# A change to a kernel

A Trainium2 kernel in Tile for eight cores. Each change is traced through the code before it is run; then its result is given, and at the end why.

## The inputs

From the reference program:

~~~python
kernel_name = 'mk_macaron_d1_jaxref_r8_ca2da3'
_drawn_inputs = setup_float32
def setup_float32(seed: int=0):
    np.random.seed(seed)
    _w = jnp.asarray
    def _L0_attn_setup():
        import jax, jax.numpy as jnp
        import numpy as np
        HEADS = 16
        def _split_heads(t, h):
            b, y, hd = t.shape
            d = hd // h
            return t.reshape(b, y, h, d).transpose(0, 2, 1, 3).reshape(b * h, y, d)
        def _merge_heads(t, b, h):
            bh, y, d = t.shape
            return t.reshape(b, h, y, d).transpose(0, 2, 1, 3).reshape(b, y, h * d)
        key = jax.random.key(0)
        ks = jax.random.split(key, 5)
        B, S, D = (8, 512, 128)
        scale = 1.0 / np.sqrt(D)
        x = jax.random.normal(ks[0], (B, S, D), dtype=jnp.float32)
        Wq = jax.random.normal(ks[1], (D, D), dtype=jnp.float32) * scale
        Wk = jax.random.normal(ks[2], (D, D), dtype=jnp.float32) * scale
        Wv = jax.random.normal(ks[3], (D, D), dtype=jnp.float32) * scale
        Wo = jax.random.normal(ks[4], (D, D), dtype=jnp.float32) * scale
        return {'x': x, 'Wq': Wq, 'Wk': Wk, 'Wv': Wv, 'Wo': Wo}
    _L0_attn_in = _L0_attn_setup()
    def _L0_ffn_setup():
        import jax, jax.numpy as jnp
        import numpy as np
        B, S, DIM = (4, 256, 128)
        E, K, HID = (8, 2, 512)
        key = jax.random.key(0)
        ks = jax.random.split(key, 8)
        init = lambda k, sh: jax.random.normal(k, sh, jnp.float32) * 0.02
        return {'x': jax.random.normal(ks[0], (B, S, DIM), jnp.float32), 'gate_w': init(ks[1], (DIM, E)), 'gate_b': jnp.zeros((E,), jnp.float32), 'w1': init(ks[2], (E, DIM, HID)), 'b1': jnp.zeros((E, HID), jnp.float32), 'w2': init(ks[3], (E, HID, DIM)), 'b2': jnp.zeros((E, DIM), jnp.float32), 'ws1': init(ks[4], (DIM, HID)), 'bs1': jnp.zeros((HID,), jnp.float32), 'ws2': init(ks[5], (HID, DIM)), 'bs2': jnp.zeros((DIM,), jnp.float32)}
    _L0_ffn_in = _L0_ffn_setup()
    _d = {'L0_attn_x': _L0_attn_in['x'], 'L0_attn_Wq': _L0_attn_in['Wq'], 'L0_attn_Wk': _L0_attn_in['Wk'], 'L0_attn_Wv': _L0_attn_in['Wv'], 'L0_attn_Wo': _L0_attn_in['Wo'], 'L0_ffn_gate_w': _L0_ffn_in['gate_w'], 'L0_ffn_gate_b': _L0_ffn_in['gate_b'], 'L0_ffn_w1': _L0_ffn_in['w1'], 'L0_ffn_b1': _L0_ffn_in['b1'], 'L0_ffn_w2': _L0_ffn_in['w2'], 'L0_ffn_b2': _L0_ffn_in['b2'], 'L0_ffn_ws1': _L0_ffn_in['ws1'], 'L0_ffn_bs1': _L0_ffn_in['bs1'], 'L0_ffn_ws2': _L0_ffn_in['ws2'], 'L0_ffn_bs2': _L0_ffn_in['bs2']}
    _x0 = _d['L0_attn_x']
    _d['L0_attn_x'] = jax.random.normal(jax.random.fold_in(jax.random.key(0), 1), (32, 256, 128), dtype=_x0.dtype)
    del _x0
    return _d
def setup_float32(seed=0):
    import zlib
    import numpy as np
    out = dict(_drawn_inputs(seed))
    spreads = {'L0_ffn_gate_b': (0.0, 0.1),
     'L0_ffn_b1': (0.0, 0.416),
     'L0_ffn_b2': (0.0, 0.1),
     'L0_ffn_bs1': (0.0, 0.317),
     'L0_ffn_bs2': (0.0, 0.1)}
    factors = {}
    for name, (base, spread) in spreads.items():
        noise = np.random.default_rng([zlib.crc32(name.encode()), seed]).standard_normal(out[name].shape)
        drawn = base * np.exp(spread * noise) if base else spread * noise
        out[name] = jnp.asarray(drawn.astype(out[name].dtype))
    for name, factor in factors.items():
        out[name] = (out[name] * factor).astype(out[name].dtype)
    return out
def setup_inputs():
    return {k: jnp.asarray(v).astype(jnp.bfloat16) for k, v in setup_float32(0).items()}
~~~

## The kernel

This version passes the check below. Lines that stand in the diff are not repeated here, as marked.

~~~python
import numpy as np
import ml_dtypes
from concourse import mybir
F32 = mybir.dt.float32
B16 = mybir.dt.bfloat16
U16 = mybir.dt.uint16
U32 = mybir.dt.uint32
A = mybir.AluOpType
ACTF = mybir.ActivationFunctionType
AX = mybir.AxisListType
ET = mybir.EngineType
EPS = 1e-5
NU = 4
def input_shard_spec():
    return {"L0_attn_x": (("core_a", "core_b", "hbm"), None, None)}
def _consts():
    p = np.arange(128)
    R = np.zeros((128, 32))
    R[p, (127 - p) // 4] = 16.0 ** ((127 - p) % 4)
    iota = np.repeat(np.arange(8)[None, :], 128, 0)
    cen = np.eye(128)
    cen[127, :] = -1.0
# ... lines 23 to 50 stand in the diff
        for k in r:
            if k in self.avail:
                o["ext"] = max(o["ext"], self.avail[k])
            if k in self.writer:
                o["deps"].add(self.writer[k])
            assert k in self.avail or k in self.writer, k
        for k in w:
            o["deps"].update(self.readers.get(k, ()))
            if k in self.writer:
                o["deps"].add(self.writer[k])
        for k in r:
            self.readers.setdefault(k, []).append(o["i"])
        for k in w:
            self.writer[k] = o["i"]
            self.readers[k] = []
        o["deps"].discard(o["i"])
# ... lines 67 to 73 stand in the diff
            for d in o["deps"]:
                succ[d].append(o["i"])
        pend_rel = {}
        for o in ops:
            for k in o["rel"]:
                pend_rel[k] = pend_rel.get(k, 0) + 1
# ... lines 80 to 86 stand in the diff
                for cls, key in o["acq"]:
# ... lines 88 to 113 stand in the diff
            done[i] = (f, eng, o["lat"])
            for k in o["rel"]:
                rel_t[k] = max(rel_t.get(k, (0.0, eng)), (f, eng))
                pend_rel[k] -= 1
# ... lines 118 to 123 stand in the diff
                    ready.add(j)
        assert len(done) == len(ops)
        return max(f for f, _, _ in done.values())
def kernel(tc, ins, outs):
    nc = tc.nc
    x_in = ins["L0_attn_x"]
# ... lines 130 to 137 stand in the diff
        def T(name, shape, dt=B16):
# ... lines 139 to 154 stand in the diff
            DT[0] += cost
# ... lines 156 to 169 stand in the diff
        dma(gb[:], g["gate_b"][:].unsqueeze(0), key="gb")
        W1 = [T(f"W1{h}", [128, 4, 512]) for h in "AB"]
        def ld_w1(h):
            for j in range(4):
                e0, d0 = (j % 2) * 4, 64 * h + (j // 2) * 32
                nr = 31 if h == 1 and j >= 2 else 32
# ... lines 176 to 189 stand in the diff
        def ld_w2(j):
            e0, js = (j % 2) * 4, j // 2
            dma(W2[32 * j:32 * j + 32],
                g["w2"][e0:e0 + 4, js * 256:js * 256 + 256, :].rearrange("e (g m) d -> g e m d", m=8),
                cost=0.8, key="W2")
        b2s = T("b2s", [9, 128])
        dma(b2s[0:8], g["b2"][:, :], key="b2s")
        dma(b2s[8:9], g["bs2"][:].unsqueeze(0), key="b2s")
        ld_w2(0)
        ld_w2(1)
        ld_x(2)
        ld_w2(2)
        ld_w2(3)
        ld_x(3)
# ... lines 204 to 209 stand in the diff
        cen = c16[:, 168:296]
        e127 = c16[0:1, 296:424]
        c32 = c16[:, 424:490].bitcast(F32)
# ... lines 213 to 220 stand in the diff
        XT = per("XT", [128, 256])
        CB = per("CB", [128, 2, 64])
        ghl = T("ghl", [128, 2, 8])
        R127 = T("R127", [128, 8, 512])
        ws1 = T("ws1", [128, 512])
        wT = T("wT", [128, 3, 128])
        BB = T("BB", [128, 2, 128])
# ... lines 228 to 234 stand in the diff
            if e == "A":
# ... lines 236 to 241 stand in the diff
            V.memset(XT[0][96:128], 1.0)
            V.memset(XA[0][64:128], 0.0)
# ... lines 244 to 269 stand in the diff
            PE.matmul(o, e127, gb[:], start=False, stop=True)
        pl.op([("PE", 0.1, 0)], pgate, r=["c16", "gt", "gb"], w=["pgd"], acq=("ms", "pgd"), prio=-20)
        pl.op([("V", 0.07, 0)], lambda e, P: V.tensor_copy(ghl[:, 0, :], P["pgd"][:, 0:8]), r=["pgd"], w=["ghi"], prio=-20)
        pl.op([("V", 0.07, 0)], lambda e, P: V.tensor_tensor(ghl[:, 1, :], P["pgd"][:, 0:8], ghl[:, 0, :], op=A.subtract),
              r=["pgd", "ghi"], w=["ghl"], rel=["pgd"], prio=-20)
        for q in (4, 5, 6, 7, 0, 1, 2, 3):
            pl.op([("PE", 0.43, 0)], lambda e, P, q=q: PE.matmul(P[f"pr{q}"], sel[:, q, :], w127[:], start=True, stop=True),
                  r=["sel", "w127"], w=[f"pr{q}"], acq=("mm", f"pr{q}"), prio=-10)
            pl.op([("A", 0.48, 0), ("V", 0.6, 0.15)], lambda e, P, q=q: copy(e, R127[:, q, :], P[f"pr{q}"]),
# ... lines 279 to 292 stand in the diff
        bbsel = T("bbsel", [9, 192])
# ... lines 294 to 302 stand in the diff
                PE.transpose(P["pwt"].bitcast(B16)[:, i * 128:(i + 1) * 128], wqkvo[:, i, :], ident)
        pl.op([("PE", 0.25, 0)], pwt, r=["wqkvo", "c16"], w=["pwt"], acq=("ms", "pwt"), prio=5)
        pl.op([("A", 0.37, 0)], lambda e, P: ACT.copy(wT[:].rearrange("p b d -> p (b d)"), P["pwt"].bitcast(B16)[:, 0:384]),
              r=["pwt"], w=["wT"], rel=["pwt"], prio=5)
        def layernorm(n, xt, xk, pr):
            st, mv = T("st" + n, [128, 2, 6], F32), T("mv" + n, [128, 2, 2], F32)
            ve, rs, xn = T("ve" + n, [128, 2], F32), T("rs" + n, [128, 2], F32), T("xn" + n, [128, 2, 128])
            for b in range(2):
                pl.op([("V", 0.2, 0)], lambda e, P, b=b: V.bn_stats(st[:, b, :], xt[:, b, :]), r=[xk[b]], w=[f"st{n}{b}"], prio=pr)
            for b in range(2):
                pl.op([("V", 0.075, 0)], lambda e, P, b=b: V.bn_aggr(mv[:, b, :], st[:, b, :]), r=[f"st{n}{b}"], w=[f"mv{n}{b}"], prio=pr)
            pl.op([("V", 0.07, 0)], lambda e, P: V.tensor_scalar(ve[:], mv[:, :, 1], EPS, None, op0=A.add),
                  r=[f"mv{n}0", f"mv{n}1"], w=["ve" + n], prio=pr)
            pl.op([("G", 0.66, 0)], lambda e, P: G_.tensor_tensor(rs[:], ve[:], nhalf[:], op=A.pow),
                  r=["ve" + n, "setup"], w=["rs" + n], prio=pr)
            for b in range(2):
                pl.op([("V", 0.24, 0)], lambda e, P, b=b: V.tensor_scalar(xn[:, b, :], xt[:, b, :], mv[:, b, 0:1], rs[:, b:b + 1],
                                                                         op0=A.subtract, op1=A.mult),
                      r=[xk[b], f"mv{n}{b}", "rs" + n], w=[f"xn{n}{b}"], prio=pr)
            return xn
        def transp(n, xn, pr):
            def f(e, P):
                o = P["pT" + n].bitcast(B16)
                for b in range(2):
                    PE.transpose(o[:, b * 128:(b + 1) * 128], xn[:, b, :], ident)
            pl.op([("PE", 0.16, 0)], f, r=[f"xn{n}0", f"xn{n}1", "c16"], w=["pT" + n], acq=("ms", "pT" + n), prio=pr)
        def prep(n, u, xt, xk, pr):
# ... lines 330 to 336 stand in the diff
            def gate(e, P):
                for b in range(2):
                    for i in range(2):
                        PE.matmul(P["pg" + n][:, b * 8:b * 8 + 8], xT[:, b * 128:(b + 1) * 128], ghl[:, i, :],
                                  start=(i == 0), stop=(i == 1))
            pl.op([("PE", 0.1, 0)], gate, r=[f"xT{u}", "ghl"], w=["pg" + n], acq=("ms", "pg" + n), prio=pr)
            mx, ix = T("mx" + n, [128, 2, 8], F32), T("ix" + n, [128, 2, 8], U32)
            rt, tags = T("rt" + n, [128, 2, 2, 32]), T("tags" + n, [128, 3, 2, 32], U16)
            hs = T("hs" + n, [128, 4, 256])
            def fmax(e, P):
                for b in range(2):
                    V.max(mx[:, b, :], P["pg" + n][:, b * 8:b * 8 + 8])
            def fidx(e, P):
                for b in range(2):
                    V.max_index(ix[:, b, :], mx[:, b, :], P["pg" + n][:, b * 8:b * 8 + 8])
            pl.op([("V", 0.15, 0)], fmax, r=["pg" + n], w=["mx" + n], prio=pr)
            pl.op([("V", 0.16, 0)], fidx, r=["pg" + n, "mx" + n], w=["ix" + n], rel=["pg" + n], prio=pr)
            ixv = ix[:, :, 0:2].rearrange("p b k -> p k b")
            pl.op([("V", 0.2, 0)], lambda e, P: V.tensor_tensor(
                rt[:], Rm.unsqueeze(1).unsqueeze(1).to_broadcast([128, 2, 2, 32]),
                ixv.unsqueeze(3).to_broadcast([128, 2, 2, 32]), op=A.mult), r=["ix" + n, "c16"], w=["rt" + n], prio=pr)
            def tagmm(e, P):
                o = P["pt" + n]
                r2 = rt[:].rearrange("p k b n -> p (k b n)")
                PE.matmul(o[:, 0:128], ones[:, 0, :], r2, start=True, stop=True)
                PE.matmul(o[:, 128:192], ones[:, 1, :], r2[:, 0:64], start=True, stop=False)
# ... lines 363 to 369 stand in the diff
            pl.op([("V", 0.07, 0)], lambda e, P: V.tensor_tensor(d[:], mx[:, :, 0], mx[:, :, 1], op=A.subtract),
                  r=["mx" + n], w=["d" + n], prio=pr + 1)
            pl.op([("A", 0.1, 0)], lambda e, P: ACT.activation(th[:], d[:], ACTF.Tanh, scale=0.5), r=["d" + n], w=["th" + n], prio=pr)
            def fcw(e, P):
                V.tensor_scalar(cw[:, 0, :], th[:], 0.5, 0.5, op0=A.mult, op1=A.add)
                V.tensor_scalar(cw[:, 1, :], th[:], -0.5, 0.5, op0=A.mult, op1=A.add)
            pl.op([("V", 0.14, 0)], fcw, r=["th" + n], w=["cw" + n], prio=pr + 1)
            pl.op([("V", 0.1, 0)], lambda e, P: V.tensor_tensor(
                oh[:], iota8.unsqueeze(1).unsqueeze(1).to_broadcast([128, 2, 2, 8]),
                ixv.unsqueeze(3).to_broadcast([128, 2, 2, 8]), op=A.is_equal), r=["ix" + n, "c16"], w=["oh" + n], prio=pr + 2)
            pl.op([("G", 0.2, 0)], lambda e, P: G_.tensor_tensor(
                ohc[:], oh[:], cw[:].unsqueeze(3).to_broadcast([128, 2, 2, 8]), op=A.mult),
                r=["oh" + n, "cw" + n], w=["ohc" + n], prio=pr + 2)
            pl.op([("G", 0.18, 0)], lambda e, P: G_.tensor_tensor(CB[u][:, :, 0:8], ohc[:, 0], ohc[:, 1], op=A.add),
                  r=["ohc" + n, f"CBi{u}"], w=[f"CB{u}"], prio=pr + 2)
            pl.op([("PE", 0.08, 0)], lambda e, P: PE.transpose(
                P["pc" + n].bitcast(B16)[:, 0:128], CB[u][:].rearrange("p b n -> p (b n)"), ident),
                r=[f"CB{u}", "c16"], w=["pc" + n], acq=("ms", "pc" + n), prio=pr + 2)
            pl.op([("V", 0.13, 0), ("A", 0.2, 0.05)], lambda e, P: copy(e, cT[:], P["pc" + n].bitcast(B16)[:, 0:128]),
                  r=["pc" + n], w=["cT" + n], rel=["pc" + n], prio=pr + 2)
            for c in range(2):
                def sh(e, P, c=c):
                    for i in range(2):
                        PE.matmul(P[f"sh{n}{c}"][:, i * 256:(i + 1) * 256], ws1[:, (2 * c + i) * 128:(2 * c + i + 1) * 128], xT[:],
                                  start=True, stop=True)
                pl.op([("PE", 0.27, 0)], sh, r=[f"xT{u}", "ws1"], w=[f"sh{n}{c}"], acq=("mm", f"sh{n}{c}"), prio=pr + 3)
                pl.op([("A", 0.48, 0)], lambda e, P, c=c: ACT.activation(
                    hs[:, 2 * c:2 * c + 2, :], P[f"sh{n}{c}"].rearrange("p (c t) -> p c t", c=2), ACTF.Gelu),
                    r=[f"sh{n}{c}"], w=[f"hs{n}{c}"], rel=[f"sh{n}{c}"], prio=pr + 3)
            return dict(tags=tags, cw=cw, cT=cT, hs=hs)
        def ffn(n, u, b, D, xt, xk, xo, ok, pr):
            nb = f"{n}{b}"
# ... lines 402 to 413 stand in the diff
                def sc(e, P, k=k):
                    if e == "V":
# ... lines 416 to 432 stand in the diff
            for i in range(2):
                def m2(e, P, i=i):
# ... lines 435 to 447 stand in the diff
            xn = layernorm(n, x1[u], x1k, pr)
            Gb, Ab, Pb, Rb, Mb, xT = (T(t + n, [128, 128]) for t in ("Gb", "Ab", "Pb", "Rb", "Mb", "xTd"))
            xT = T("xTa" + n, [128, 256])
            zm, zc, mz = T("zm" + n, [128, 16, 8], F32), T("zc" + n, [128, 8], F32), T("mz" + n, [128, 1], F32)
            t, den, rd, ez = (T(s + n, [128, 8], F32) for s in ("tz", "den", "rd", "ez"))
            sz, rz = T("sz" + n, [128, 1], F32), T("rz" + n, [128, 1], F32)
            def pe(key, r, f, dur=0.09):
                pl.op([("PE", dur, 0)], f, r=r, w=[key + n], acq=("ms", key + n), prio=pr)
            def ev_(key, dst, wkey):
                pl.op([("V", 0.2, 0), ("A", 0.2, 0.06)], lambda e, P: copy(e, dst[:], P[key + n][:, 0:128]),
                      r=[key + n], w=[wkey + n], rel=[key + n], prio=pr)
            def fG(e, P):
                for s in range(2):
                    PE.matmul(P["pG" + n][:, 0:128], xn[:, s, :], xn[:, s, :], start=(s == 0), stop=(s == 1))
            pe("pG", [f"xn{n}0", f"xn{n}1"], fG, 0.16)
            ev_("pG", Gb, "Gb")
            pe("pA", ["Gb" + n, "wT"], lambda e, P: PE.matmul(P["pA" + n][:, 0:128], Gb[:], wT[:, 0, :], start=True, stop=True))
            ev_("pA", Ab, "Ab")
            pe("pZ", ["Ab" + n, "wT"], lambda e, P: PE.matmul(P["pZ" + n][:, 0:128], wT[:, 1, :], Ab[:], start=True, stop=True))
            pl.op([("V", 0.2, 0)], lambda e, P: V.tensor_tensor(
                zm[:], P["pZ" + n][:, 0:128].rearrange("p (a j) -> p a j", a=16),
                maskS.unsqueeze(2).to_broadcast([128, 16, 8]), op=A.mult), r=["pZ" + n, "c16"], w=["zm" + n], rel=["pZ" + n], prio=pr)
            transp(n, xn, pr + 0.5)
            pl.op([("A", 0.26, 0.0), ("V", 0.2, 0.1)], lambda e, P: copy(e, xT[:], P["pT" + n].bitcast(B16)[:, 0:256]),
                  r=["pT" + n], w=["xTa" + n], rel=["pT" + n], prio=pr + 0.5)
            pl.op([("V", 0.2, 0)], lambda e, P: V.tensor_reduce(zc[:], zm[:].rearrange("p a j -> p j a"), axis=AX.X, op=A.add),
                  r=["zm" + n], w=["zc" + n], prio=pr)
            pl.op([("V", 0.08, 0)], lambda e, P: V.tensor_reduce(mz[:], zc[:], axis=AX.X, op=A.max, negate=True),
                  r=["zc" + n], w=["mz" + n], prio=pr)
            pl.op([("A", 0.19, 0)], lambda e, P: ACT.activation(t[:], zc[:], ACTF.Tanh, bias=mz[:]), r=["zc" + n, "mz" + n], w=["tz" + n], prio=pr)
            pl.op([("V", 0.07, 0)], lambda e, P: V.tensor_scalar(den[:], t[:], -1.0, 1.0, op0=A.mult, op1=A.add),
                  r=["tz" + n], w=["den" + n], prio=pr)
            pl.op([("V", 0.12, 0)], lambda e, P: V.reciprocal(rd[:], den[:]), r=["den" + n], w=["rd" + n], prio=pr)
            pl.op([("V", 0.08, 0)], lambda e, P: V.tensor_scalar(ez[:], rd[:], -0.5, None, op0=A.add, op1=A.add, accum_out=sz[:]),
                  r=["rd" + n], w=["ez" + n], prio=pr)
            pl.op([("V", 0.075, 0)], lambda e, P: V.reciprocal(rz[:], sz[:]), r=["ez" + n], w=["rz" + n], prio=pr)
            pl.op([("V", 0.2, 0)], lambda e, P: V.scalar_tensor_tensor(
                Pb[:].rearrange("p (a j) -> p a j", a=16), ez[:].unsqueeze(1).to_broadcast([128, 16, 8]), rz[:],
                mask1.unsqueeze(2).to_broadcast([128, 16, 8]), op0=A.mult, op1=A.mult),
                r=["ez" + n, "rz" + n, "c16"], w=["Pb" + n], prio=pr)
            pe("pR", ["Pb" + n, "wqkvo"], lambda e, P: PE.matmul(P["pR" + n][:, 0:128], Pb[:], wqkvo[:, 3, :], start=True, stop=True))
            ev_("pR", Rb, "Rb")
            pe("pM", ["Rb" + n, "wT"], lambda e, P: PE.matmul(P["pM" + n][:, 0:128], Rb[:], wT[:, 2, :], start=True, stop=True))
            ev_("pM", Mb, "Mb")
            def fO(e, P):
                for b in range(2):
                    PE.matmul(P["pO" + n][:, b * 128:(b + 1) * 128], xT[:, b * 128:(b + 1) * 128], Mb[:], start=True, stop=True)
            pe("pO", ["xTa" + n, "Mb" + n], fO, 0.16)
            for b in range(2):
                pl.op([("V", 0.2, 0)], lambda e, P, b=b: V.tensor_tensor(
# ... lines 498 to 518 stand in the diff
            xk = [f"x{u}", f"x{u}"]
            x1k, x2k, x3k = ([f"x{i}{u}0", f"x{i}{u}1"] for i in (1, 2, 3))
# ... lines 521 to 534 stand in the diff
~~~

## The check

Each version is built for the chip and then run in the instruction-level simulator with its race detector on. The run must end, and the outputs must be finite and agree with the reference within bounds. A version can fail by a data race, a semaphore race, a deadlock, NaN or inf, wrong values, a read of memory that it has not written, or a refusal by the build. The simulator fills memory that was never written with NaN and refuses most reads of bytes that still belong to an earlier tile. Tile gives a tile its slot at its first write; tiles of one tag take their slots in the order in which the code first writes them, while other ready work may be reordered; a deadlock over slots is found when the kernel is built. The race detector takes semaphore waits and drains, with what follows from them, as order. Queue order serves between TensorE's matmuls and transposes, except in the row-tile case below; on another engine it does not order a compute instruction's write after an earlier compute instruction's read, whatever the distance. It also counts as data races, when nothing orders them, two engines on one PSUM bank and 32-partition quadrant, reads included; two matmuls from different row tiles of one tiling mode into one bank and quadrant; and two Pool instructions in which different Q7 cores both read or both write the same 16 partitions, the cores being counted from each operand's start partition. A wait on an engine's compute instruction covers its earlier compute instructions. Most reads of SBUF or PSUM bytes last written under another tensor's name are refused, padding included.

## Change 1, to the kernel above

~~~diff
--- before.py
+++ after.py
@@ -23,28 +23,31 @@
     cen[127, 127] = 0.0
     e127 = np.zeros((128, 128))
     e127[0, 127] = 1.0
-    k = p[:, None]
-    sel = [(k == 4 * ((p[None, :] // 32) % 2) + q) * 1.0 for q in range(4)]
-    sel += [s * ((p[None, :] != 95) & (p[None, :] != 127)) for s in sel]
-    sel = np.concatenate(sel, 1)[:8].astype(ml_dtypes.bfloat16)
     mask = (p[:, None] // 8 == np.arange(16)[None, :]) * (0.5 / np.sqrt(8.0))
     mask1 = (p[:, None] // 8 == np.arange(16)[None, :]) * 1.0
     off = (((p // 32) % 2) * 8 * 0x1111)[:, None]
     c32 = np.concatenate([off, mask, mask1], 1).astype(np.float32)
     c16 = np.concatenate([np.eye(128), R, iota, cen, e127], 1).astype(ml_dtypes.bfloat16)
     c16 = np.concatenate([c16, c32.view(np.uint16).view(ml_dtypes.bfloat16)], 1)
+    k = p[:8, None]
+    sel = [(k == 4 * ((p[None, :] // 32) % 2) + q) * 1.0 for q in range(4)]
+    sel += [s * ((p[None, :] != 95) & (p[None, :] != 127)) for s in sel]
+    sel = np.concatenate(sel, 1).astype(ml_dtypes.bfloat16)
     return c16, sel
 class Planner:
     XHOP = 0.19
     SHOP = 0.06
+    LOOK = 0.0
     def __init__(self):
+        self.busy = {}
         self.ops, self.writer, self.readers, self.avail, self.slots = [], {}, {}, {}, {}
     def hop(self, a, b):
         return self.XHOP if a != b else 0.0 if a == "PE" else self.SHOP
     def ext(self, key, t):
         self.avail[key] = t
-    def pool(self, cls, aps):
-        self.slots[cls] = [[0.0, "PE", ap] for ap in aps]
+    def banks(self, aps, caps):
+        self.bank = [[0.0, "PE", ap] for ap in aps]
+        self.slots = {cls: [[0.0, "PE", None] for _ in range(n)] for cls, n in caps.items()}
     def op(self, alts, fn, r=(), w=(), acq=None, rel=(), prio=0.0, lat=0.0):
         acq = () if acq is None else [acq] if isinstance(acq, tuple) else acq
         o = dict(i=len(self.ops), alts=alts, fn=fn, acq=acq, rel=rel, prio=prio, lat=lat, deps=set(), ext=0.0)
@@ -67,7 +70,7 @@
         self.ops.append(o)
     def run(self):
         ops = self.ops
-        free, done, held = {}, {}, {}
+        free, done, held, toks = dict(self.busy), {}, {}, {}
         left = [len(o["deps"]) for o in ops]
         succ = [[] for _ in ops]
         for o in ops:
@@ -80,7 +83,7 @@
         rel_t = {}
         ready = {o["i"] for o in ops if not left[o["i"]]}
         while ready:
-            best = None
+            cands = []
             for i in ready:
                 o = ops[i]
                 got = []
@@ -88,26 +91,37 @@
                     cand = [s for s in self.slots[cls] if s[0] is not None]
                     if not cand:
                         break
-                    got.append((key, min(cand, key=lambda s: s[0])))
+                    tok = min(cand, key=lambda s: s[0])
+                    cand = [s for s in self.bank if s[0] is not None]
+                    if not cand:
+                        break
+                    got.append((key, min(cand, key=lambda s: s[0]), tok))
                 if len(got) < len(o["acq"]):
                     continue
+                base = o["ext"]
+                for _, s, k in got:
+                    base = max(base, k[0])
+                best = None
                 for eng, dur, pen in o["alts"]:
-                    t = max(free.get(eng, 0.0), o["ext"])
-                    for _, s in got:
+                    t = max(free.get(eng, 0.0), base)
+                    for _, s, _k in got:
                         t = max(t, s[0] + self.hop(s[1], eng))
                     for d in o["deps"]:
                         f, e, l = done[d]
                         t = max(t, f + l + self.hop(e, eng))
-                    key2 = (t + pen, o["prio"], i)
-                    if best is None or key2 < best[0]:
-                        best = (key2, i, eng, dur, t, got)
-            assert best is not None, "no op can be placed"
-            _, i, eng, dur, t, got = best
+                    if best is None or t + pen < best[0]:
+                        best = (t + pen, t, eng, dur)
+                cands.append((best[1], o["prio"], i, best[2], best[3], got))
+            assert cands, "no op can be placed"
+            first = min(cands)
+            _, _, i, eng, dur, got = min((c for c in cands if c[3] == first[3] and c[0] <= first[0] + self.LOOK), key=lambda c: (c[1], c[0], c[2]))
+            t = next(c[0] for c in cands if c[2] == i)
             o = ops[i]
             ready.discard(i)
-            for k, s in got:
+            for k, s, tok in got:
                 held[k] = s
-                s[0] = None
+                toks[k] = tok
+                s[0] = tok[0] = None
             o["fn"](eng, {k: s[2] for k, s in held.items()})
             f = t + dur
             free[eng] = f
@@ -118,6 +132,7 @@
                 if not pend_rel[k]:
                     s = held.pop(k)
                     s[0], s[1] = rel_t[k]
+                    toks.pop(k)[0] = s[0]
             for j in succ[i]:
                 left[j] -= 1
                 if not left[j]:
@@ -130,8 +145,8 @@
     out = outs[0]
     g = {k.replace("L0_ffn_", "").replace("L0_attn_", ""): v for k, v in ins.items()}
     c16_np, sel_np = _consts()
+    sel_d = nc.inline_tensor(sel_np, name="sel")
     c16_d = nc.inline_tensor(c16_np, name="c16")
-    sel_d = nc.inline_tensor(sel_np, name="sel")
     V, G_, ACT, PE, SP = nc.vector, nc.gpsimd, nc.scalar, nc.tensor, nc.sync
     pl = Planner()
     with tc.sbuf_pool(name="cst", bufs=1) as C, tc.psum_pool(name="ps", bufs=1) as PS:
@@ -139,16 +154,11 @@
             return C.tile(shape, dt, name=name)
         def per(name, shape, dt=B16, n=NU):
             return [T(f"{name}{i}", shape, dt) for i in range(n)]
-        mmb = [PS.tile([128, 512], F32, name=f"mm{i}") for i in range(4)]
-        htb = [PS.tile([128, 8, 128], B16, name=f"ht{i}") for i in range(1)]
-        msb = [PS.tile([128, 2, 256], F32, name=f"msb{i}") for i in range(2)]
-        acb = PS.tile([128, 4, 128], F32, name="accs")
-        pl.pool("mm", [t[:] for t in mmb])
-        pl.pool("ht", [t[:] for t in htb])
-        pl.pool("ms", [msb[i // 2][:, i % 2, :] for i in range(4)])
-        pl.pool("accg", [None])
-        pl.pool("acc", [acb[:, i, :] for i in range(4)])
+        bk = [PS.tile([128, 512], F32, name=f"bk{i}") for i in range(8)]
+        pl.banks([t[:] for t in bk], dict(mm=4, ht=2, ms=3, acc=2))
         xs = per("x", [128, 2, 128])
+        loads = tc.manual_schedule(engines={ET.SP})
+        loads.__enter__()
         DT = [1.5]
         def dma(dst, src, cost=0.37, key=None):
             SP.dma_start(dst, src)
@@ -156,14 +166,19 @@
             if key:
                 pl.ext(key, DT[0] + 0.3)
         def ld_x(u):
-            dma(xs[u][:], x_in[u].rearrange("(p s) d -> p s d", s=2), key=f"x{u}")
+            pat = "(p s) d -> p s d" if u < NU - 1 else "(s p) d -> p s d"
+            dma(xs[u][:], x_in[u].rearrange(pat, s=2), key=f"x{u}")
         ld_x(0)
-        w127 = T("w127", [8, 512])
-        dma(w127[:], g["w1"][:, 127, :], key="w127")
-        sel = T("sels", [8, 8, 128])
-        dma(sel[:], sel_d[:].rearrange("k (q p) -> k q p", q=8), key="sel")
+        w127 = T("w127", [128, 512])
+        sel = T("sels", [128, 8, 128])
+        ones = T("ones", [128, 3, 128])
+        V.memset(ones[:, 0], 1.0)
+        V.memset(w127[:], 0.0)
+        V.memset(sel[:], 0.0)
         c16 = T("c16s", list(c16_np.shape))
         dma(c16[:], c16_d[:], key="c16")
+        dma(w127[0:8], g["w1"][:, 127, :], key="w127")
+        dma(sel[0:8], sel_d[:].rearrange("k (q p) -> k q p", q=8), key="sel")
         gt = T("gt", [128, 8])
         dma(gt[:], g["gate_w"][:, :], key="gt")
         gb = T("gb", [1, 8])
@@ -176,14 +191,13 @@
                 dma(W1[h][32 * j:32 * j + nr], g["w1"][e0:e0 + 4, d0:d0 + nr, :].rearrange("e g n -> g e n"),
                     cost=0.4, key=f"W1{h}")
         ld_w1(1)
-        dma(W1[1][95:96], g["b1"][0:4, :].unsqueeze(0), key="W11")
-        dma(W1[1][127:128], g["b1"][4:8, :].unsqueeze(0), key="W11")
+        dma(W1[1][95:128:32], g["b1"][:, :].rearrange("(e q) n -> e q n", e=2), key="W11")
         ld_w1(0)
+        ld_x(1)
         ws1r = T("ws1r", [128, 512])
         dma(ws1r[:], g["ws1"][:, :], key="ws1r")
         bs1 = T("bs1", [1, 512])
         dma(bs1[:], g["bs1"][:].unsqueeze(0), key="bs1")
-        ld_x(1)
         ws2 = T("ws2", [128, 4, 128])
         dma(ws2[:], g["ws2"][:, :].rearrange("(c p) d -> p c d", c=4), key="ws2")
         W2 = T("W2", [128, 4, 8, 128])
@@ -204,6 +218,7 @@
         wqkvo = T("wqkvo", [128, 4, 128])
         for i, nme in enumerate(["Wq", "Wk", "Wo", "Wv"]):
             dma(wqkvo[:, i, :], g[nme][:, :], key="wqkvo")
+        loads.__exit__(None, None, None)
         ident = c16[:, 0:128]
         Rm = c16[:, 128:160]
         iota8 = c16[:, 160:168]
@@ -213,8 +228,10 @@
         off = c32[:, 0:1]
         maskS = c32[:, 1:17]
         mask1 = c32[:, 17:33]
-        ones = T("ones", [128, 3, 128])
         nhalf = T("nhalf", [128, 2], F32)
+        pl.ext("ones0", 0.3)
+        pl.busy["V"] = 1.1
+        pl.busy["SP"] = 12.5
         wrm = T("wrm", [128, 2])
         XA = per("XA", [128, 256])
         XB = per("XB", [128, 256])
@@ -228,7 +245,7 @@
         x1 = per("x1_", [128, 2, 128], F32)
         x2 = per("x2_", [128, 2, 128], F32)
         x3 = per("x3_", [128, 2, 128])
-        ev = per("ev", [128, 8, 256])
+        ev = per("ev", [128, 8, 256], n=NU - 1) + per("evh", [64, 8, 256], n=2)
         def eng(e):
             return {"V": V, "G": G_, "A": ACT}[e]
         def copy(e, o, i):
@@ -236,6 +253,7 @@
                 ACT.copy(o, i)
             else:
                 eng(e).tensor_copy(o, i)
+        pl.busy["G"] = 1.65
         def setup(e, P):
             V.memset(wrm[:], 0.0)
             V.memset(nhalf[:], -0.5)
@@ -244,26 +262,28 @@
             V.memset(XB[0][0:64], 0.0)
             V.memset(CB[0][:], 0.0)
             V.memset(CB[0][:, :, 8:9], 1.0)
-            V.memset(ones[:, 0:2], 1.0)
+            V.memset(ones[:, 1, 0:64], 1.0)
             V.memset(ones[:, 1, 64:128], 0.0)
             V.memset(ones[:, 2, 0:64], 0.0)
             V.memset(ones[:, 2, 64:128], 1.0)
-        pl.op([("V", 0.9, 0)], setup, w=["setup", "XTi0", "XAi0", "XBi0", "CBi0"], prio=-99)
+        pl.op([("V", 1.0, 0)], setup, w=["setup", "XTi0", "XAi0", "XBi0", "CBi0"], prio=-99)
         def warm(e, P):
             ACT.activation(wrm[:, 1:2], wrm[:, 0:1], ACTF.Gelu)
         pl.op([("A", 1.5, 0)], warm, r=["setup"], prio=-99)
         for u in range(1, NU):
-            def setu(e, P, u=u):
-                G_.memset(XT[u][96:128], 1.0)
-                G_.memset(XA[u][64:128], 0.0)
-                G_.memset(XB[u][0:64], 0.0)
-                G_.memset(CB[u][:], 0.0)
-                G_.memset(CB[u][:, :, 8:9], 1.0)
-            pl.op([("G", 0.9, 0)], setu, w=[f"XTi{u}", f"XAi{u}", f"XBi{u}", f"CBi{u}"], prio=-50 if u < 3 else -2)
-        for i in range(64):
-            pl.op([("PE", 0.108, 0)], lambda e, P, i=i: PE.matmul(
-                P[f"fl{i}"].bitcast(F32).rearrange("p a b -> p (a b)")[:, 0:128], ones[:, 0, :], ones[:, 0, :], start=True, stop=True),
-                r=["setup"], acq=("ht", f"fl{i}"), rel=[f"fl{i}"], prio=1000)
+            alts = [("V", 0.16, 0.02), ("G", 0.26, 0)]
+            pl.ext(f"late{u}", (0.0, 0.0, 9.0, 12.0)[u])
+            pl.op(alts, lambda e, P, u=u: eng(e).memset(XT[u][96:128], 1.0), r=[f"late{u}"], w=[f"XTi{u}"], prio=u - 3)
+            pl.op(alts, lambda e, P, u=u: eng(e).memset(XA[u][64:128], 0.0), r=[f"late{u}"], w=[f"XAi{u}"], prio=u - 3)
+            pl.op(alts, lambda e, P, u=u: eng(e).memset(XB[u][0:64], 0.0), r=[f"late{u}"], w=[f"XBi{u}"], prio=u - 3)
+            def setcb(e, P, u=u):
+                eng(e).memset(CB[u][:], 0.0)
+                eng(e).memset(CB[u][:, :, 8:9], 1.0)
+            pl.op([("V", 0.2, 0.02), ("G", 0.4, 0)], setcb, r=[f"late{u}"], w=[f"CBi{u}"], prio=u - 3)
+        for i in range(100):
+            pl.op([("PE", 0.108 if i < 36 else 0.06, 0)], lambda e, P, i=i: PE.matmul(
+                P[f"fl{i}"][:, 0:128], ones[:, 0, :], ones[:, 0, :], start=True, stop=True),
+                r=["ones0"], acq=("ht", f"fl{i}"), rel=[f"fl{i}"], prio=1000 + i)
         def pgate(e, P):
             o = P["pgd"][:, 0:8]
             PE.matmul(o, cen, gt[:], start=True, stop=False)
@@ -279,14 +299,14 @@
                   r=[f"pr{q}"], w=[f"R{q}"], rel=[f"pr{q}"], prio=-10)
         for h in (1, 0):
             for q in range(4):
-                pl.op([("V", 0.335, 0), ("G", 1.1, 0.3)],
+                pl.op([("V", 0.335, 0), ("G", 1.1, 0.2)],
                       lambda e, P, q=q, h=h: eng(e).tensor_tensor(W1[h][:, q], W1[h][:, q], R127[:, 4 * h + q], op=A.subtract),
                       r=[f"W1{h}", f"R{4 * h + q}"], w=[f"W1{h}{q}"], prio=-8 - h)
         def pws(e, P):
             PE.matmul(P["pws"], cen, ws1r[:], start=True, stop=False)
             PE.matmul(P["pws"], e127, bs1[:], start=False, stop=True)
-        pl.op([("PE", 0.7, 0)], pws, r=["c16", "ws1r", "bs1"], w=["pws"], acq=("mm", "pws"), prio=-7)
-        pl.op([("A", 0.48, 0)], lambda e, P: ACT.copy(ws1[:], P["pws"]), r=["pws"], w=["ws1"], rel=["pws"], prio=-7)
+        pl.op([("PE", 0.7, 0)], pws, r=["c16", "ws1r", "bs1"], w=["pws"], acq=("mm", "pws"), prio=1)
+        pl.op([("A", 0.48, 0)], lambda e, P: ACT.copy(ws1[:], P["pws"]), r=["pws"], w=["ws1"], rel=["pws"], prio=1)
         def pbb(e, P):
             for b in range(2):
                 PE.matmul(P["pbb"][:, b * 128:(b + 1) * 128], bbsel[0:9, 64 - 64 * b:192 - 64 * b], b2s[:], start=True, stop=True)
@@ -294,9 +314,9 @@
         def mkbb(e, P):
             G_.memset(bbsel[:], 0.0)
             G_.tensor_copy(bbsel[:, 64:73], c16[0:9, 0:9])
-        pl.op([("G", 0.3, 0)], mkbb, r=["c16"], w=["bbsel"], prio=2)
+        pl.op([("G", 0.3, 0)], mkbb, r=["c16", "late2"], w=["bbsel"], prio=2)
         pl.op([("PE", 0.2, 0)], pbb, r=["bbsel", "b2s"], w=["pbb"], acq=("ms", "pbb"), prio=0)
-        pl.op([("A", 0.27, 0)], lambda e, P: ACT.copy(BB[:].rearrange("p b d -> p (b d)"), P["pbb"]),
+        pl.op([("A", 0.27, 0)], lambda e, P: ACT.copy(BB[:].rearrange("p b d -> p (b d)"), P["pbb"][:, 0:256]),
               r=["pbb"], w=["BB"], rel=["pbb"], prio=0)
         def pwt(e, P):
             for i in range(3):
@@ -330,7 +350,7 @@
             xn = layernorm(n, xt, xk, pr)
             transp(n, xn, pr)
             xT, xa, xb = XT[u], XA[u], XB[u]
-            pl.op([("V", 0.2, 0)], lambda e, P: V.tensor_copy(xT[0:127], P["pT" + n].bitcast(B16)[0:127, 0:256]),
+            pl.op([("V", 0.2, 0), ("A", 0.27, 0.1)], lambda e, P: copy(e, xT[0:127], P["pT" + n].bitcast(B16)[0:127, 0:256]),
                   r=["pT" + n, f"XTi{u}"], w=[f"xT{u}"], rel=["pT" + n], prio=pr)
             pl.op([("G", 0.34, 0)], lambda e, P: G_.tensor_copy(xa[0:64], xT[0:64]), r=[f"xT{u}", f"XAi{u}"], w=[f"xa{u}"], prio=pr)
             pl.op([("G", 0.34, 0)], lambda e, P: G_.tensor_copy(xb[64:128], xT[64:128]), r=[f"xT{u}", f"XBi{u}"], w=[f"xb{u}"], prio=pr)
@@ -363,7 +383,12 @@
                 PE.matmul(o[:, 128:192], ones[:, 2, :], r2[:, 64:128], start=False, stop=True)
             pl.op([("PE", 0.16, 0)], tagmm, r=["rt" + n, "setup"], w=["pt" + n], acq=("ms", "pt" + n), prio=pr)
             tf = tags[:].rearrange("p k b n -> p (k b n)")
-            pl.op([("V", 0.325, 0)], lambda e, P: V.tensor_scalar(tf, P["pt" + n][:, 0:192], off, None, op0=A.add),
+            def ftag(e, P):
+                if e == "V":
+                    V.tensor_scalar(tf, P["pt" + n][:, 0:192], off, None, op0=A.add)
+                else:
+                    ACT.activation(tf, P["pt" + n][:, 0:192], ACTF.Identity, bias=off)
+            pl.op([("V", 0.325, 0), ("A", 0.3, 0.05)], ftag,
                   r=["pt" + n, "c16"], w=["tags" + n], rel=["pt" + n], prio=pr)
             d, th, cw = T("d" + n, [128, 2], F32), T("th" + n, [128, 2], F32), T("cw" + n, [128, 2, 2], F32)
             oh, ohc, cT = T("oh" + n, [128, 2, 2, 8], F32), T("ohc" + n, [128, 2, 2, 8], F32), T("cT" + n, [128, 128])
@@ -402,12 +427,11 @@
             h, hT = T("h" + nb, [128, 8, 2, 64]), T("hT" + nb, [128, 8, 128])
             tags, cw, sl = D["tags"], D["cw"], slice(b * 128, (b + 1) * 128)
             for k in range(2):
-                def m1a(e, P, k=k):
-                    PE.matmul_sparse(P[f"m{nb}{k}"], XA[u][:, sl], tags[:, k, b, :], W1[0][:], start=True, stop=False)
-                    PE.matmul_sparse(P[f"m{nb}{k}"], XB[u][:, sl], tags[:, k, b, :], W1[1][:], start=False, stop=True)
-                pl.op([("PE", 0.53, 0)], m1a,
-                      r=[f"xa{u}", f"xb{u}", "tags" + n] + [f"W1{i}{q}" for i in range(2) for q in range(4)],
-                      w=[f"m{nb}{k}"], acq=("mm", f"m{nb}{k}"), prio=pr)
+                for i, (X, xk_) in enumerate(((XB, "xb"), (XA, "xa"))):
+                    pl.op([("PE", 0.265, 0)], lambda e, P, k=k, i=i, X=X: PE.matmul_sparse(
+                        P[f"m{nb}{k}"], X[u][:, sl], tags[:, k, b, :], W1[1 - i][:], start=(i == 0), stop=(i == 1)),
+                        r=[f"{xk_}{u}", "tags" + n] + [f"W1{1 - i}{q}" for q in range(4)] + ([f"m{nb}{k}_0"] if i else []),
+                        w=[f"m{nb}{k}"] if i else [f"m{nb}{k}_0"], acq=None if i else ("mm", f"m{nb}{k}"), prio=pr - 0.01 * i)
                 pl.op([("A", 0.48, 0)], lambda e, P, k=k: ACT.activation(
                     h[:, :, k, :], P[f"m{nb}{k}"].rearrange("p (j m) -> p m j", m=8), ACTF.Gelu),
                     r=[f"m{nb}{k}"], w=[f"hg{nb}{k}"], rel=[f"m{nb}{k}"], prio=pr)
@@ -416,17 +440,23 @@
                         V.tensor_scalar(h[:, :, k, :], h[:, :, k, :], cw[:, k, b:b + 1], None, op0=A.mult)
                     else:
                         G_.tensor_scalar(h[:, :, k, :], h[:, :, k, :], cw[:, k, b:b + 1], 1.0, op0=A.mult, op1=A.mult)
-                pl.op([("V", 0.263, 0.35), ("G", 0.66, 0)], sc, r=[f"hg{nb}{k}", "cw" + n], w=[f"h{nb}{k}"], prio=pr)
-            def tr(e, P):
-                for m in range(8):
-                    PE.transpose(P["ht" + nb][:, m, :], h[:, m].rearrange("p k j -> p (k j)"), ident)
-            pl.op([("PE", 0.55, 0)], tr, r=[f"h{nb}0", f"h{nb}1", "c16"], w=["ht" + nb], acq=("ht", "ht" + nb), prio=pr + 0.1)
-            for i in range(2):
-                pl.op([("V", 0.331, 0), ("A", 0.48, 0.1)],
-                      lambda e, P, i=i: copy(e, hT[:, 4 * i:4 * i + 4], P["ht" + nb][:, 4 * i:4 * i + 4]),
-                      r=["ht" + nb], w=[f"hT{nb}{i}"], rel=["ht" + nb], prio=pr)
+                pl.op([("V", 0.263, 0.35), ("G", 0.66, 0)] if n != f"s{NU - 1}" else [("V", 0.263, 0), ("G", 0.66, 0.3)], sc, r=[f"hg{nb}{k}", "cw" + n], w=[f"h{nb}{k}"], prio=pr)
+            if n[0] == "f":
+                pl.op([("SP", 1.2, 0)], lambda e, P: SP.dma_start_transpose(hT[:], h[:].rearrange("p m k j -> p (m k j)")),
+                      r=[f"h{nb}0", f"h{nb}1"], w=[f"hT{nb}0", f"hT{nb}1"], prio=pr, lat=1.5)
+            else:
+                for i in range(2):
+                    hk = f"ht{nb}{i}"
+                    def tr(e, P, i=i, hk=hk):
+                        o = P[hk].bitcast(B16).rearrange("p (m t) -> p m t", m=8)
+                        for m in range(4):
+                            PE.transpose(o[:, m, :], h[:, 4 * i + m].rearrange("p k j -> p (k j)"), ident)
+                    pl.op([("PE", 0.27, 0)], tr, r=[f"h{nb}0", f"h{nb}1", "c16"], w=[hk], acq=("ht", hk), prio=pr + 0.1)
+                    pl.op([("V", 0.331, 0), ("A", 0.48, 0.1)],
+                          lambda e, P, i=i, hk=hk: copy(e, hT[:, 4 * i:4 * i + 4].rearrange("p m t -> p (m t)"), P[hk].bitcast(B16)[:, 0:512]),
+                          r=[hk], w=[f"hT{nb}{i}"], rel=[hk], prio=pr)
             def s2(e, P):
-                o = P["o" + nb]
+                o = P["o" + nb][:, 0:128]
                 for c in range(4):
                     PE.matmul(o, D["hs"][:, c, sl], ws2[:, c, :], start=(c == 0), stop=False)
                 PE.matmul(o, D["cT"][:], BB[:, b, :], start=False, stop=False)
@@ -435,13 +465,13 @@
                     if i == 0:
                         s2(e, P)
                     for m in range(4 * i, 4 * i + 4):
-                        PE.matmul_sparse(P["o" + nb], hT[:, m, :], tags[:, 2, b, :], W2[:, :, m, :], start=False, stop=(m == 7))
+                        PE.matmul_sparse(P["o" + nb][:, 0:128], hT[:, m, :], tags[:, 2, b, :], W2[:, :, m, :], start=False, stop=(m == 7))
                 if i == 0:
                     pl.op([("PE", 0.62, 0)], m2, r=[f"hT{nb}0", "W2", "tags" + n, f"hs{n}0", f"hs{n}1", "ws2", "cT" + n, "BB"],
-                          w=["o2" + nb], acq=[("acc", "o" + nb), ("accg", "og" + nb)], prio=pr - 0.3)
+                          w=["o2" + nb], acq=("acc", "o" + nb), prio=pr - 0.3)
                 else:
-                    pl.op([("PE", 0.28, 0)], m2, r=[f"hT{nb}1", "o2" + nb], w=["o3" + nb], rel=["og" + nb], prio=pr - 9)
-            pl.op([("V", 0.2, 0)], lambda e, P: V.scalar_tensor_tensor(xo[:, b, :], P["o" + nb], 0.5, xt[:, b, :], op0=A.mult, op1=A.add),
+                    pl.op([("PE", 0.28, 0)], m2, r=[f"hT{nb}1", "o2" + nb], w=["o3" + nb], prio=pr - 9)
+            pl.op([("V", 0.2, 0)], lambda e, P: V.scalar_tensor_tensor(xo[:, b, :], P["o" + nb][:, 0:128], 0.5, xt[:, b, :], op0=A.mult, op1=A.add),
                   r=["o3" + nb, xk[b]], w=[ok[b]], rel=["o" + nb], prio=pr - 1)
         def attn(n, u, pr):
             x1k, x2k = [f"x1{u}0", f"x1{u}1"], [f"x2{u}0", f"x2{u}1"]
@@ -498,21 +528,21 @@
                     x2[u][:, b, :], P["pO" + n][:, b * 128:(b + 1) * 128], x1[u][:, b, :], op=A.add),
                     r=["pO" + n, x1k[b]], w=[x2k[b]], rel=["pO" + n], prio=pr)
         ov = out[:, :, :].rearrange("(r u) (p s) d -> u p r s d", u=NU, s=2)
-        def gather(u, bs):
-            n = len(bs) * 128
-            dst = ev[u][:].rearrange("p (b r) d -> p b (r d)", b=1)[:, 0, :] if n == 256 else None
-            e_ = ev[u][:] if n == 256 else T(f"evh{u}{bs[0]}", [128, 8, 128])[:]
+        coll = {}
+        def open_collective(e, P):
+            coll["ctx"] = tc.collective(replica_groups=[list(range(8))], shared_outs=[t[:] for t in ev], sems=NU + 1)
+            coll["cc"] = coll["ctx"].__enter__()
+        def gather(i, u, bs):
             def f(e, P):
-                with tc.collective(replica_groups=[list(range(8))], shared_outs=[e_], sems=1) as cc:
-                    (recv,) = cc.sems
-                    cc.remote_dma_broadcast_einops(e_, x3[u][:, bs[0]:bs[0] + len(bs)].rearrange("p b d -> p (b d)"),
-                                                   remote_sem=recv, repeat="R p f -> S p R f")
-                    cc.wait_inc(recv, 16, acquire=[e_])
-                if n == 256:
-                    SP.dma_start(out=ov[u].rearrange("p r s d -> p r (s d)"), in_=e_)
-                else:
-                    SP.dma_start(out=ov[u][:, :, bs[0], :], in_=e_)
-            pl.op([("G", 0.3, 0)], f, r=[f"x3{u}{b}" for b in bs], prio=90)
+                cc = coll["cc"]
+                pat = "R p f -> S p R f" if len(bs) == 2 else "R (q t) f -> S q R (t f)"
+                cc.remote_dma_broadcast_einops(ev[i][:], x3[u][:, bs[0]:bs[-1] + 1].rearrange("p b d -> p (b d)"),
+                                               remote_sem=cc.sems[i], repeat=pat, sizes={} if len(bs) == 2 else {"t": 2})
+                cc.wait_inc(cc.sems[i], 16, acquire=[ev[i][:]])
+                o = ov[u].rearrange("p r s d -> p r (s d)") if len(bs) == 2 else oh[u][bs[0]]
+                SP.dma_start(out=o, in_=ev[i][:])
+            pl.op([("G", 0.1, 0)], f, r=[f"x3{u}{b}" for b in bs] + ["coll"], prio=90)
+        oh = out[:, :, :].rearrange("(r u) (s q t) d -> u s q r (t d)", u=NU, s=2, t=2)
         DU = 5.6
         DD, EE = {}, {}
         for u in range(NU):
@@ -521,14 +551,19 @@
             DD[u] = prep(f"f{u}", u, xs[u], xk, DU * u - 8 if u else -30)
             for b in range(2):
                 ffn(f"f{u}", u, b, DD[u], xs[u], xk, x1[u], x1k, DU * (u + b / 2))
+        pl.op([("G", 0.1, 0)], open_collective, r=[f"hTf{u}{b}0" for u in range(NU) for b in range(2)], w=["coll"], prio=DU * 6)
         for u in range(NU):
             x1k, x2k, x3k = ([f"x{i}{u}0", f"x{i}{u}1"] for i in (1, 2, 3))
             attn(f"a{u}", u, DU * u + 4)
             EE[u] = prep(f"s{u}", u, x2[u], x2k, DU * u + 5)
             for b in range(2):
                 ffn(f"s{u}", u, b, EE[u], x2[u], x2k, x3[u], x3k, DU * (4 + u + b / 2))
-            for bs in ([0], [1]) if u == NU - 1 else ([0, 1],):
-                gather(u, bs)
-        with tc.manual_schedule(engines={ET.PE, ET.DVE, ET.Activation, ET.Pool}):
+            if u < NU - 1:
+                gather(u, u, [0, 1])
+            else:
+                gather(u, u, [0])
+                gather(u + 1, u, [1])
+        with tc.manual_schedule(engines={ET.PE, ET.DVE, ET.Activation, ET.Pool, ET.SP}):
             end = pl.run()
+            coll["ctx"].__exit__(None, None, None)
         print("planned", end)
~~~

### Trace

1. The hunks, in order.
- `_consts`: `sel` is built from `p[:8, None]`.
- Planner: eight whole banks plus class tokens, a `busy` table and a new choice rule.
- Inline tensors are declared in swapped order. PSUM becomes `bk0..7`.
- Loads: the SP manual schedule, `w127` and `sels` on 128 partitions, early `ones`, a strided b1 DMA, a new layout for x[3].
- `ev`: 3 tiles of [128,8,256] and 2 of [64,8,256].
- Memsets are split over V/G, and 100 warm matmuls use class `ht`.
- `xT` and tags may go to ACT; the first FFN matmul is split in two.
- `hT` comes by DMA transpose in the "f" layers and in half banks in the "s" layers; `accg` is gone.
- One collective with 5 semaphores, with a new half gather; SP joins the final manual schedule.

2. `sel`: k has shape [8,1] and each entry is [8,128]; concatenating eight gives [8,1024]. The old code made 128 rows and cut to 8, so the values are the same.

3. Padding: does `PE.matmul(P[f"pr{q}"], sel[:, q, :], w127[:])` read rows 8 to 127 unwritten? `V.memset(w127[:], 0.0)` and `V.memset(sel[:], 0.0)` cover all rows, and the DMAs into `[0:8]` come later in program order, with Tile adding the wait. Rows 8 to 127 add 0·0. Closed.

4. `ones`: plane 0 is set before the loads; plane 1 is 1 on columns 0:64 and 0 on 64:128; plane 2 is the reverse. All three are written under the one name before `tagmm`, which lists "setup".

5. b1: rows 64..94 and 96..126 come from j=2 and 3 with nr=31. `W1[1][95:128:32]` names 95 and 127; the source `(e q) n -> e q n` with e=2 gives [2,4,512], rows 0:4 to 95 and 4:8 to 127. These are the old assignments, and the partition is in dim 0, as the Trainium skill requires of a DMA.

6. PSUM: 8 tiles of 2 KiB make 16 KiB, the whole memory. Operands were resized where the shape matters: `P["pbb"][:, 0:256]`, `P["o" + nb][:, 0:128]`, `P[hk].bitcast(B16)[:, 0:512]` against writes m=0..3 of 128. `pr`, `pws`, `sh` and `m` use the full 512. `pwt` reads bf16 0:384, and three transposes write that. Each acquisition owns a bank, so two engines meet on one bank only through Tile's own dependencies on one tile.

7. Accumulation: the first half has `start=(i == 0)` with XB and W1[1]; the second has XA and W1[0] with stop. Other PE work may fall between, but in other banks; the skill's zero region is one 2 KiB bank, so no foreign start clears these bits. Removing `accg` is safe for the same reason: each `o` has its own bank now.

8. Planner starvation: can tokens lock? mm has 4. Four `m_0` halves of f0 (b=0,1, k=0,1) could hold all of them while the second halves need `W10q`, which needs `R0..3`, which need `pr0..3` in mm. But `m_0` needs `W11q`, made after the later W11 loads, while `pr0..3` need only `sel` and `w127`, loaded earlier, with prio -10 against about 0. They are placed first. acc holders wait for `hT..1`, whose `ht` tokens release after a copy that acquires nothing. ms holders also release by copies. Total caps are 11 over 8 banks: the 2 acc banks can wait on an `ht` bank, but mm and ms drain by themselves. Closed for the printed durations.

9. Choice code: `cands` tuples are (t, prio, i, eng, dur, got), i is unique, and the unpack matches. Tokens are set None together with banks and returned in `toks.pop(k)[0]`. A warm op acquires and releases its own key in one op: `held` is set before release. All right.

10. Tags on ACT: `ACT.activation(tf, ..., ACTF.Identity, bias=off)` computes in fp32 per the skill; tags reach at most 65535, exact in fp32. The output is uint16 in SBUF, not a narrow PSUM write. `off` is [128,1] fp32.

11. `xT` on ACT writes 0:127; row 127 comes from the memset of 96:128 through `XTi`. Memsets on Pool take the same partition ranges as the old `setu`; XA 64:128 and the `xa` copy 0:64 are disjoint.

12. DMA transpose: `h` is [128,(m k j)] = [128,1024] bf16, out [128,8,128]; block m is h[:,m].T, what the PE did. The dtype is 2 bytes, the partitions are 128, the engine is SP. One stream only, so the two-stream corruption does not arise. The skill also warns about transposes beside remote writes: `open_collective` reads every `hTf{u}{b}0`, so all eight transposes precede the collective in SP's order, and Tile serializes transposes against remote sends.

13. Layout of x[3]: token = 128s+p. LN, gating and FFN act per token, and attention uses Gram sums over all 256 tokens, so order does not matter. Output `oh`: token = 128s+2q+t. Source partition p=2q+t and `R (q t) f -> S q R (t f)` give [64,8,256], matching `ev[3]`, `ev[4]` and `oh[3][b]` of [64,8,256]. Values land right.

14. Does the source step partitions in a later dim? (q t) merges back to p, and the destination (t f) merges to 256, so both sides have a form led by the partition. How the helper lowers it is not printed; nothing on the page shows a refusal.

15. Collective: sems=5, `cc.sems[i]` for i=0..4, each waited once for 16, as with the single one before; no semaphore is shared. The SP output DMA follows `wait_inc(..., acquire=...)`. `x3[3][:,0:1]` is sent while the V write of block 1 touches other bytes. All cores run the same order, so Pool waits in gather u can be met by every peer.

16. Deadlock by order: SP's output DMAs wait for Pool, and no transpose stands behind them. Pool's wait depends on the peers' sends, each issued before its own wait.

17. Weighing: no fault was followed to a failure. The riskiest new access is the half gather with its split partition, closed by the matching shapes of step 13 and the merge in step 14; next is the long-open collective, closed by the "coll" key and its separate semaphores. The forecast is a pass, with the helper lowering as the remaining risk.

Verdict before the run: it passes the check (chance of passing: 66 in 100).

### Result

The version passed the check.

## Why change 1 passed

A near version failed with a data race:

~~~text
   bass_rust.RaceCondition: Serialization hazard on a cycle of cores: each core sends the next a remote DMA, all can be in flight at once, and on each core one crossbar transpose can be in flight together with the DMA that arrives and the one it sends.
   core 0 > core 1: I-449 (complete once core 1's semaphore $255 >= 12); core 1's transpose I-635 (complete once core 1's semaphore $118 >= 64)
   core 1 > core 0: I-449 (complete once core 0's semaphore $255 >= 4); core 0's transpose I-635 (complete once core 0's semaphore $118 >= 64)
~~~

From that version to this one:

~~~diff
--- before.py
+++ after.py
@@ -530,4 +530,7 @@
         ov = out[:, :, :].rearrange("(r u) (p s) d -> u p r s d", u=NU, s=2)
         coll = {}
+        def open_collective(e, P):
+            coll["ctx"] = tc.collective(replica_groups=[list(range(8))], shared_outs=[t[:] for t in ev], sems=NU + 1)
+            coll["cc"] = coll["ctx"].__enter__()
         def gather(i, u, bs):
             def f(e, P):
@@ -539,5 +542,5 @@
                 o = ov[u].rearrange("p r s d -> p r (s d)") if len(bs) == 2 else oh[u][bs[0]]
                 SP.dma_start(out=o, in_=ev[i][:])
-            pl.op([("G", 0.1, 0)], f, r=[f"x3{u}{b}" for b in bs], prio=90)
+            pl.op([("G", 0.1, 0)], f, r=[f"x3{u}{b}" for b in bs] + ["coll"], prio=90)
         oh = out[:, :, :].rearrange("(r u) (s q t) d -> u s q r (t d)", u=NU, s=2, t=2)
         DU = 5.6
@@ -549,4 +552,5 @@
             for b in range(2):
                 ffn(f"f{u}", u, b, DD[u], xs[u], xk, x1[u], x1k, DU * (u + b / 2))
+        pl.op([("G", 0.1, 0)], open_collective, r=[f"hTf{u}{b}0" for u in range(NU) for b in range(2)], w=["coll"], prio=DU * 6)
         for u in range(NU):
             x1k, x2k, x3k = ([f"x{i}{u}0", f"x{i}{u}1"] for i in (1, 2, 3))
@@ -560,7 +564,6 @@
                 gather(u, u, [0])
                 gather(u + 1, u, [1])
-        with tc.collective(replica_groups=[list(range(8))], shared_outs=[t[:] for t in ev], sems=NU + 1) as cc:
-            coll["cc"] = cc
-            with tc.manual_schedule(engines={ET.PE, ET.DVE, ET.Activation, ET.Pool, ET.SP}):
-                end = pl.run()
+        with tc.manual_schedule(engines={ET.PE, ET.DVE, ET.Activation, ET.Pool, ET.SP}):
+            end = pl.run()
+            coll["ctx"].__exit__(None, None, None)
         print("planned", end)
~~~

The riskiest place is the meeting of the new `SP.dma_start_transpose(hT[:], ...)` with traffic between cores. The Trainium skill, on hangs, gives the rule: remote writes, even ones that only raise a semaphore, must not close a cycle of cores on which each core has a crossbar transpose in flight with the write that arrives and the one it sends.

What keeps this out is the `open_collective` op. It reads `hTf{u}{b}0` for all four u and both b, so the planner emits it after all eight transposes, and `gather` needs "coll". Tile serializes transposes against remote sends, so each core's remote writes wait for its own transposes. No core then has a transpose in flight with what it sends, and the cycle is broken.

The near version entered the collective before `pl.run()` emitted any transpose. Its message pairs remote DMA I-449 with transpose I-635, in both directions between cores 0 and 1. I-449 is likely traffic issued at that entry, since its id is the lower; the message does not name its source line. If so, the sends come first there, and by the message Tile's serializing does not keep a later transpose from being in flight with them. What differs is the entry moved behind the transposes, the "coll" key on `gather`, and the exit moved into the manual schedule; the run without them fails. On a chip this hazard is a DMA hang by the skill page; not run there.

The trace in hindsight. The forecast was right. Step 12 decided it: transposes before the collective. Its "in SP's order" is false: the opening is a Pool op (`"G"`), placed by the planner's "hT" keys, with Tile serializing.

Step 16, "SP's output DMAs wait for Pool" and "Pool's wait depends on the peers' sends", and step 15, "Pool waits in gather u": `cc.wait_inc` executes nothing by default; the SP output DMA waits through `acquire`.

Step 4, "before the loads": the memset follows `ld_x(0)`. Step 8, "ms holders also release by copies": `pgd` is released by a subtract, `pg` by `max_index`. Its "whose `ht` tokens release after a copy" holds only for the "s" layers: in the "f" layers `hT` comes from the DMA transpose and takes no `ht` token.

Step 17 ranked the half gather riskiest; the transposes beside remote writes were. The pass settles step 14's open doubt about the helper, whose lowering is not printed, and step 8's planner order, in the build and simulator.

To carry over. When a change adds crossbar transposes to a kernel with remote writes, check that each core's transposes are ordered before everything its collective sends, the traffic at its opening included, by finding where the collective is entered relative to the last transpose.
